# A change to a kernel

A Trainium2 kernel in raw Bass. Each change is traced through the code before it is run; then its result is given, and at the end why.

## The inputs

From the reference program:

~~~python
kernel_name = 'mk_sandwich_d1_jaxref_r8_6a6fe5'
~~~

The reference program's inputs, by name, type and shape:

~~~text
L0_attn_x: float32 [4, 512, 128]
L0_attn_w_qkv: float32 [384, 128]
L0_attn_w_out: float32 [128, 128]
L0_ffn_router_w: float32 [128, 8]
L0_ffn_w1: float32 [8, 128, 128]
L0_ffn_w2: float32 [8, 128, 128]
L0_ffn_shared_gate_up: float32 [128, 256]
L0_ffn_shared_down: float32 [128, 128]
L0_ffn_shared_gate_w: float32 [128, 1]
~~~

## The kernel

This version passes the check below. Parts that the changes do not touch are left out, as marked.

~~~python
import math
from contextlib import ExitStack
import concourse.bass as bass
from concourse import mybir
F32 = mybir.dt.float32
F32R = mybir.dt.float32r
U32 = mybir.dt.uint32
ACT = mybir.ActivationFunctionType
ALU = mybir.AluOpType
AX = mybir.AxisListType
P = 128
B, T, D = 4, 512, 128
NT = T // P
HT = NT // 2
TH = T // 2
H, HD = 16, 8
G = 4
HG = H // G
KEYS = 64
KB = NT * KEYS
KH = KB // 2
# ... lines 22 to 24 left out
VW = 32
QSCALE = float(HD) ** -0.5
# ... lines 27 to 39 stand in the diff
    return 4 + n % 2 if n < E + 2 else (2, 4, 3)[(n - E - 2) % 3]
def output_bank(m, tile=0):
    if m == (E + 1) * B - 1 and tile >= HT:
# ... lines 43 to 46 left out
def weighted(m, tiles=NT):
    b, k = m // (E + 1), m % (E + 1) - 1
    mine = [(c, j) for c in range(B) for j in range(-1, E) if scalar_k(c, j) == scalar_k(b, k)]
# ... lines 50 to 54 left out
def program(nc, x, w_qkvT, w_outT, router_w, w1, w2, gate_up, down, gate_w, xp, consts, out):
    with ExitStack() as ctx:
        def sb(name, shape, dt=F32):
            return ctx.enter_context(nc.sbuf_tensor(name, shape, dt))
# ... lines 59 to 65 stand in the diff
        xTh = sb("xTh", [P, T], F32R)
        xTl = sb("xTl", [P, T], F32R)
        wqkv_n = sb("wqkv_n", [P, 3, D])
        wqkvh = sb("wqkvh", [P, 3, D], F32R)
        wqkvl = sb("wqkvl", [P, 3, D], F32R)
        woT = sb("woT", [P, D])
        qch = sb("qch", [P, T], F32R)
        qcl = sb("qcl", [P, T], F32R)
        kch = sb("kch", [P, KB], F32R)
        kcl = sb("kcl", [P, KB], F32R)
# ... lines 76 to 86 stand in the diff
        rden = sb("rden", [P, 2, 2, H, 2])
        Y = sb("Y", [P, NT, D])
        O = sb("O", [P, 2, NT, D])
        oT = sb("oT", [P, T])
        TR = sb("TR", [P, B, NT, D])
        X3 = sb("X3", [P, NT, D])
        XH = sb("XH", [P, B, T], F32R)
        XL = sb("XL", [P, B, T], F32R)
# ... lines 95 to 119 left out
        CW = sb("CW", [P, B, NT, E])
        nmx = sb("nmx", [P, B, 3, NT])
        SG = sb("SG", [P, B, NT])
# ... lines 123 to 127 left out
        NM = sb("NM", [P, 4, B, NT])
# ... lines 129 to 131 left out
        ps = [ctx.enter_context(nc.psum_tensor(f"bank{i}", [P, 512], F32)) for i in range(8)]
        S1, S2 = ps[0:2], ps[2:4]
# ... lines 134 to 143 stand in the diff
        ld_x = [sem(f"ld_x{b}") for b in range(B)]
        ld_xp = [sem(f"ld_xp{b}") for b in range(B)]
# ... lines 146 to 152 stand in the diff
        out_v = out.rearrange("b (t p) d -> b p t d", p=P)
        def bank(t, n, w=P):
            return t[:, 0:n * w].rearrange("p (n w) -> p n w", n=n)
        def y_bank(b):
# ... lines 157 to 162 stand in the diff
            name, value = made(b, k)
            engine.wait_ge(S[name], value)
# ... lines 165 to 169 left out
        def _(sp):
            sp.dma_start(XP[:, 0, HT:NT], xp_v[0][:, HT:NT]).then_inc(ld_x0[1], 16)
            sp.dma_start(wqkv_n[:], w_qkvT.rearrange("d (c n) -> d c n", c=3)).then_inc(S["ld_wqkv"], 16)
            sp.dma_start(XP[:, 1], xp_v[1]).then_inc(ld_xp[1], 16)
            for b in range(2, B):
                sp.dma_start(XP[:, b], xp_v[b]).then_inc(ld_xp[b], 16)
            sp.dma_start(rwn[:, 0:E], router_w).then_inc(S["ld_rw"], 16)
# ... lines 177 to 191 stand in the diff
            for h in range(2):
                sp.wait_ge(S["f2"], NT * (B - 1) + HT * (h + 1))
                sp.dma_start(out_v[B - 1][:, HT * h:HT * (h + 1)],
                             FO[:, (B - 1) % 2, HT * h:HT * (h + 1)]).then_inc(stored[B - 1], 16)
            for b in range(B):
                sp.wait_ge(stored[b], 16 if b < B - 1 else 32)
        @block.gpsimd
        def _(pool):
            nc.gpsimd.memset(nhalf[:], -0.5).then_inc(S["nhalf_set"], 1)
            nc.gpsimd.memset(base[:, :, 0:E], math.e).then_inc(S["base_set"], 1)
            nc.gpsimd.memset(base[:, :, E:E + 1], 1 / math.e).then_inc(S["base_set"], 1)
            nc.gpsimd.memset(rwn[:, E + 1:RC], 0.0).then_inc(S["rwz"], 1)
            nc.gpsimd.memset(Vb[:], 0.0).then_inc(S["vzero"], 1)
            pool.wait_ge(S["vzero"], 1)
            for j in range(2):
                for u in range(2):
                    nc.gpsimd.memset(Vb[KEYS * j:KEYS * (j + 1), u, :, :, 2 * HD + j:2 * HD + j + 1],
                                     1.0).then_inc(S["vones"], 1)
            def w_low(lo, full, hi, hs_, n, signal):
                pool.wait_ge(hs_, n)
                nc.gpsimd.tensor_tensor(lo, full, hi.bitcast(F32), ALU.subtract).then_inc(signal, 1)
# ... lines 213 to 225 left out
            def powers_0(h):
                t0, t1 = HT * h, HT * (h + 1)
                pool.wait_ge(ve[0], h + 1)
                if h == 0:
                    pool.wait_ge(S["nhalf_set"], 1)
                    pool.wait_ge(S["vones"], 4)
                nc.gpsimd.tensor_tensor(RS[:, 0, 0, t0:t1], VE[:, 0, 0, t0:t1], nhalf[:, t0:t1],
                                        ALU.pow).then_inc(pw[0], 1)
            def powers(k, b):
                pool.wait_ge(ve[k], b + 2 if k == 0 else b + 1)
# ... lines 236 to 241 stand in the diff
            powers(0, 2)
            w_low(rwl[:], rwn[:], rwh[:], S["rwhs"], 1, S["rwls"])
# ... lines 244 to 277 left out
        def _(pe):
            mm, tp = nc.tensor.matmul, nc.tensor.transpose
            def warm_up(n, width, to=S1[0]):
                for _ in range(n):
                    mm(to[:, 0:width], Y[:, 0], Y[:].rearrange("p t d -> p (t d)")[:, 0:width], start=True, stop=True)
# ... lines 283 to 293 left out
            def qkv_0(h):
                pe.wait_ge(S["xh"], h + 1)
                pe.wait_ge(S["xl"], h + 1)
                if h == 0:
                    pe.wait_ge(S["wTh"], 1)
                    pe.wait_ge(S["wTl"], 1)
                t0, t1 = TH * h, TH * (h + 1)
                split3((PD, S2[1])[h][:, 0:KH], wqkvh[:, 1], wqkvl[:, 1],
                       xTh[:, t0:t1:2], xTl[:, t0:t1:2]).then_inc(S["kc"], 1)
                split3((PC, S2[0])[h][:, 0:TH], wqkvh[:, 0], wqkvl[:, 0],
# ... lines 304 to 327 stand in the diff
                    pe.wait_ge(S["xn"], NT * b + t + 1)
                    i = tp(PA[:, t * P:(t + 1) * P], XN[:, b % 2, t], ident)
                i.then_inc(S["xT_ps"], 1)
# ... lines 331 to 337 stand in the diff
                pe.wait_ge(S["kh"], b + 2)
                pe.wait_ge(S["kl"], b + 2)
                for half in range(2):
                    if half == 1:
# ... lines 342 to 361 stand in the diff
                    mm(o, xkh[:, s], wqkvh[:, 2], start=True, stop=False)
# ... lines 363 to 387 stand in the diff
                    pe.wait_ge(S["avc"], NT * b)
# ... lines 389 to 411 stand in the diff
                pe.wait_ge(S["vones"], 4)
                for half in range(2):
                    n = (b * NT + s) * 2 + half
                    pe.wait_ge(S["ex"], n + 1)
# ... lines 416 to 429 left out
            def output_T(b):
                pe.wait_ge(S["on"], 2 * (b + 1))
                for s in range(NT):
                    i = tp(PD[:, s * P:(s + 1) * P], O[:, b % 2, s], ident)
                i.then_inc(S["oT_ps"], 1)
            def project(b):
                pe.wait_ge(S["oTs"], b + 1)
# ... lines 437 to 443 stand in the diff
                    wait_weighted(pe, E - 1)
                for s in range(NT):
                    i = mm(y_bank(b)[:, s * P:(s + 1) * P], oT[:, s * P:(s + 1) * P], woT[:], start=True, stop=True)
                i.then_inc(S["y"], 1)
            def moe_in(b):
                pe.wait_ge(S["x3n"], NT * (b + 1))
# ... lines 450 to 458 left out
            def router(b):
# ... lines 460 to 463 left out
                for s in range(NT):
                    xh, xl = XH[:, b, s * P:(s + 1) * P], XL[:, b, s * P:(s + 1) * P]
# ... lines 466 to 481 left out
            select_k_0(1)
            warm_up(1, TH)
# ... lines 484 to 516 stand in the diff
                attend(i, 0)
                scores_q(i + 1, 1)
# ... lines 519 to 539 left out
                attend_T(i, 3)
            def hidden(n, wh, wl, b):
# ... lines 542 to 548 stand in the diff
                        pe.wait_ge(S["hp"], 1)
                    elif n >= 2:
                        wait_made(pe, 0, max(n - 4, -1))
                elif n < E + 5:
                    if n == E + 2:
                        pe.wait_ge(S["ex"], 8 * B)
# ... lines 555 to 604 left out
            max_T(i)
# ... lines 606 to 631 stand in the diff
            expert_o(0, 2)
# ... lines 633 to 666 left out
        def _(act):
            A = nc.scalar.activation
            act.dma_start(XP[:, 0, 0:HT], xp_v[0][:, 0:HT]).then_inc(ld_x0[0], 16)
            act.dma_start(cst[:], consts).then_inc(S["ld_cst"], 16)
            def normalise_x_0(h):
                act.wait_ge(nm[0], h + 1)
                act.wait_ge(ld_x0[h], 16)
                for t in range(HT * h, HT * (h + 1)):
                    A(XN[:, 0, t], XP[:, 0, t], ACT.Identity, scale=RS[:, 0, 0, t:t + 1],
                      bias=NM[:, 0, 0, t:t + 1]).then_inc(S["xn"], 1)
            def x_high_0(h):
                act.wait_ge(S["xT_ps"], h + 1)
                A(xTh[:, TH * h:TH * (h + 1)], (PA, PBk)[h][:, 0:TH], ACT.Copy).then_inc(S["xh"], 1)
            def k_high_0(h):
                act.wait_ge(S["kc"], h + 1)
                A(kch[:, KH * h:KH * (h + 1)], (PD, S2[1])[h][:, 0:KH], ACT.Copy).then_inc(S["kh"], 1)
# ... lines 683 to 696 stand in the diff
                act.wait_ge(ld_xp[b], 16)
                if b >= 2:
                    act.wait_ge(S["xT_ps"], b)
                for t in range(NT):
                    A(XN[:, b % 2, t], XP[:, b, t], ACT.Identity, scale=RS[:, 0, b, t:t + 1],
                      bias=NM[:, 0, b, t:t + 1]).then_inc(S["xn"], 1)
            def x_high(b):
                act.wait_ge(S["xT_ps"], b + 2)
                act.wait_ge(*((S["qc"], 2) if b == 1 else (S["kc"], b + 1)))
                act.wait_ge(S["xk"], 2 * b)
# ... lines 707 to 716 stand in the diff
                A(qch[:], PBk[:], ACT.Copy, scale=QSCALE).then_inc(S["qh"], 1)
                act.wait_ge(S["kc"], b + 2)
                act.wait_ge(S["ks_ps"], 2 * b)
                A(kch[:], PA[:, 0:KB], ACT.Copy).then_inc(S["kh"], 1)
            def o_copy(b):
                act.wait_ge(S["oT_ps"], b + 1)
# ... lines 723 to 725 left out
            def y_copy(b):
                act.wait_ge(S["y"], b + 1)
                if b >= 1:
                    act.wait_ge(S["tr"], NT * b)
                A(Y[:], bank(y_bank(b), NT), ACT.Copy).then_inc(S["yc"], 1)
            def q_rows(b, g):
# ... lines 732 to 743 stand in the diff
                    act.wait_ge(S["vones"], 4)
                if b >= 2:
                    act.wait_ge(S["pv"], NT * (b - 1))
                v = (PBk if b else PD)[:].rearrange("p (j two c) -> p j two c", two=2, c=HD)
                o = Vb[:, b % 2].rearrange("p s j c -> p (s j) c")
                for j in range(2):
                    A(o[:, :, j * HD:(j + 1) * HD], v[:, :, j], ACT.Copy,
                      scale=cst[:, C_VM + j:C_VM + j + 1]).then_inc(S["vb"], 1)
# ... lines 752 to 757 left out
            def exps(b, s, halves=(0, 1)):
                for half in halves:
                    n = (b * NT + s) * 2 + half
                    act.wait_ge(S["s2"], n + 1)
                    if n >= 4:
                        act.wait_ge(S["pv"], (n - 4) // 2 + 1)
                    A(Pr[:, n % 4], bank(S2[s2_bank(n)], 4), ACT.Exp).then_inc(S["ex"], 1)
            def normalise_3(b, tiles=range(NT)):
# ... lines 766 to 768 left out
                for t in tiles:
                    A(X3[:, t], TR[:, b, t], ACT.Identity, scale=RS[:, 2, b, t:t + 1],
                      bias=NM[:, 2, b, t:t + 1]).then_inc(S["x3n"], 1)
# ... lines 772 to 774 left out
            def router_exp(b):
                act.wait_ge(S["dl"], 2 * (b + 1))
                A(EX[:, b, :, 0:E], DL[:, b, :, 0:E], ACT.Exp).then_inc(S["ez"], 1)
                A(EX[:, b, :, E:E + 1], DL[:, b, :, E:E + 1], ACT.Exp, scale=-1.0).then_inc(S["ez"], 1)
            act.wait_ge(S["nhalf_set"], 1)
            A(warm[:], nhalf[:, 0:1], ACT.Exp)
            act.wait_ge(S["ld_wqkv"], 16)
# ... lines 782 to 808 stand in the diff
            A(rwh[:], rwn[:], ACT.Copy).then_inc(S["rwhs"], 1)
# ... lines 810 to 832 stand in the diff
                if i == 0:
                    normalise_x(2)
# ... lines 835 to 837 left out
                if p1:
                    x_high(i + 2)
                exps(i, 2)
                attended(i, 1)
                exps(i, 3)
                if p1:
# ... lines 844 to 851 stand in the diff
                    act.wait_ge(S["ld_w1"], 16)
                    A(w1h[:], w1n[:], ACT.Copy).then_inc(S["w1hs"], 1)
# ... lines 854 to 857 left out
            def tanh(k):
                n, m = (0, 0) if k < 0 else (k + 2, k + 1)
                act.wait_ge(S["h"], n + 1)
                if m == 0:
                    act.wait_ge(S["s2"], 8 * (B - 1))
                if m >= 2:
                    act.wait_ge(S["sh0"], m - 1)
                A(th[:, m % 2], ps[hidden_bank(n)][:], ACT.Tanh, scale=0.5).then_inc(S["th_s"], 1)
# ... lines 866 to 881 left out
            def weight(b, k):
# ... lines 883 to 891 left out
                for t in range(NT):
                    A(acc[:, b, t] if k < 0 else Tm[:, k // 2, t], ps[output_bank(n)][:, t * P:(t + 1) * P], ACT.Copy,
                      scale=SG[:, b, t:t + 1] if k < 0 else CW[:, b, t, k:k + 1]).then_inc(S["yb"], 1)
            def finish_out(b, t0=0, t1=NT):
# ... lines 896 to 898 left out
                for t in range(t0, t1):
                    act.wait_ge(S["f1"], NT * b + t + 1)
                    A(FO[:, b % 2, t], acc[:, b, t], ACT.Identity, bias=mh[:, b, t:t + 1]).then_inc(S["f2"], 1)
            i = B - 1
# ... lines 903 to 913 stand in the diff
            attended(i, 0)
            exps(i, 2)
            tanh(2)
# ... lines 917 to 954 left out
        def _(dve):
# ... lines 956 to 983 left out
            def k_low_0(h):
                n0, n1 = KH * h, KH * (h + 1)
                dve.wait_ge(S["kh"], h + 1)
                V.tensor_tensor(kcl[:, n0:n1], (PD, S2[1])[h][:, 0:KH], kch[:, n0:n1].bitcast(F32),
                                ALU.subtract).then_inc(S["kl"], 1)
            def q_low_0(h):
                t0, t1 = TH * h, TH * (h + 1)
                dve.wait_ge(S["qh"], h + 1)
# ... lines 992 to 1004 stand in the diff
                                       op0=ALU.mult, op1=ALU.mult).then_inc(nm[k], 1)
            def weights_low():
                dve.wait_ge(S["wTh"], 1)
                V.tensor_tensor(wqkvl[:], wqkv_n[:], wqkvh[:].bitcast(F32), ALU.subtract).then_inc(S["wTl"], 1)
# ... lines 1009 to 1011 left out
            def x_low(b):
                dve.wait_ge(S["xh"], b + 2)
                dve.wait_ge(*((S["qc"], 2) if b == 1 else (S["kc"], b + 1)))
                dve.wait_ge(S["xk"], 2 * b)
                V.tensor_tensor(xTl[:], PA[:], xTh[:].bitcast(F32), ALU.subtract).then_inc(S["xl"], 1)
            def qk_low(b):
                dve.wait_ge(S["qh"], b + 2)
                V.scalar_tensor_tensor(out=qcl[:], in0=PBk[:], scalar=QSCALE, in1=qch[:].bitcast(F32),
# ... lines 1020 to 1058 stand in the diff
                V.reciprocal(rden[:, b % 2, c], o[:, :, 2 * HD:2 * HD + 2]).then_inc(S["rd"], 1)
                dve.wait_ge(S["rd"], 2 * b + c + 1)
                V.tensor_tensor(O[:, b % 2, 2 * c:2 * c + 2].rearrange("p s (j two d) -> p (s j) two d", two=2, d=HD),
                                o[:, :, 0:2 * HD].rearrange("p j (two d) -> p j two d", two=2),
# ... lines 1063 to 1077 left out
                V.tensor_tensor(XL[:, b], x3_bank(b)[:], XH[:, b].bitcast(F32), ALU.subtract).then_inc(S["x3l"], 1)
            def route(b):
                dve.wait_ge(S["rt"], b + 1)
                V.tensor_copy(LG[:, b], bank(x3_bank(b), NT, RC)).then_inc(S["lg"], 1)
# ... lines 1082 to 1087 left out
            def route2(b):
# ... lines 1089 to 1109 left out
                half = TANH if b == 0 else 0
                for e0, e1, c in ((0, half, 0.5), (half, E, 1.0)):
                    if e1 > e0:
                        V.scalar_tensor_tensor(out=CW[:, b, :, e0:e1], in0=EQ[:, b, 0, :, e0:e1], scalar=c,
# ... lines 1114 to 1120 stand in the diff
            neg_mean_0(0)
            weights_low()
# ... lines 1123 to 1127 left out
            k_low_0(0)
            q_low_0(0)
# ... lines 1130 to 1153 stand in the diff
                    stats_x(2)
                maxima(i + 1, 1)
# ... lines 1156 to 1175 left out
                if i >= 1:
                    neg_mean(2, i - 1)
# ... lines 1178 to 1184 stand in the diff
                dve.wait_ge(S["ys"], n + 1)
                if k == 0:
# ... lines 1187 to 1234 left out
            def gated(b):
                n = (E + 2) * b + 1
                dve.wait_ge(S["h"], n + 1)
                wait_made(dve, b, -1)
                h_ = (hs0 if b == 0 else hs)[:, 3]
# ... lines 1240 to 1246 stand in the diff
            route2(i - 3)
            residual(i - 1)
# ... lines 1249 to 1301 left out
            finish(B - 1, HT, NT)
def constants():
    import numpy as np
    c = np.zeros((P, C_END), np.float32)
# ... lines 1306 to 1320 stand in the diff
    grid = np.arange(rows * SNAKE).reshape(rows, SNAKE)
    grid[1::2] = grid[1::2, ::-1]
    flat = grid.reshape(-1)
    return flat[flat < T]
_INS = ["L0_attn_x", "L0_attn_w_qkv", "L0_attn_w_out", "L0_ffn_router_w", "L0_ffn_w1", "L0_ffn_w2",
        "L0_ffn_shared_gate_up", "L0_ffn_shared_down", "L0_ffn_shared_gate_w"]
def kernel(**inputs):
    import numpy as np
    import concourse.bacc as bacc
    from concourse.bass_utils import run_bass_kernel_spmd as run
    nc = bacc.Bacc("TRN2", target_bir_lowering=False, num_devices=1)
    arrays, args = {}, []
# ... lines 1333 to 1338 stand in the diff
        arrays[f"in_{n}"] = a
        args.append(nc.dram_tensor(f"in_{n}", a.shape, mybir.dt.from_np(a.dtype), kind="ExternalInput").ap())
    out = nc.dram_tensor("out", (B, T, D), F32, kind="ExternalOutput").ap()
# ... lines 1342 to 1344 left out
~~~

## The check

Each version is built for the chip and then run in the instruction-level simulator with its race detector on. The run must end, and the outputs must be finite and agree with the reference within bounds. A version can fail by a data race, a semaphore race, a deadlock, NaN or inf, wrong values, a read of memory that it has not written, or a refusal by the build. The simulator fills memory that was never written with NaN and refuses most reads of bytes that still belong to an earlier tile. The race detector takes semaphore waits and drains, with what follows from them, as order. Queue order serves between TensorE's matmuls and transposes, except in the row-tile case below; on another engine it does not order a compute instruction's write after an earlier compute instruction's read, whatever the distance. It also counts as data races, when nothing orders them, two engines on one PSUM bank and 32-partition quadrant, reads included; two matmuls from different row tiles of one tiling mode into one bank and quadrant; and two Pool instructions in which different Q7 cores both read or both write the same 16 partitions, the cores being counted from each operand's start partition. A wait on an engine's compute instruction covers its earlier compute instructions. Most reads of SBUF or PSUM bytes last written under another tensor's name are refused, padding included.

## Change 1, to the kernel above

~~~diff
--- before.py
+++ after.py
@@ -27,13 +27,19 @@
 EPS = 1e-5
 ADDED = 4
 TANH = 4
-MROW = 96
+Q4 = P // 32
+MROW = 3 * HD
+PART = P // 2
 C_ID = 0
-C_HM = C_ID + P
-C_ONE = C_HM + HG
-C_VM = C_ONE + G * HG
+C_KM = C_ID + P
+C_KO = C_KM + 2
+C_VM = C_KO + 2
 C_IO = C_VM + 2
 C_END = C_IO + E
+SEL_Q = 0
+SEL_K = SEL_Q + 4 * P
+SEL_L = SEL_K + 4 * P
+SEL_END = SEL_L + 4 * P + HD
 def hidden_bank(n):
     if n == E + 4:
         return 1
@@ -59,7 +65,7 @@
         def sem(name):
             return ctx.enter_context(nc.semaphore(name))
         cst = sb("cst", [P, C_END])
-        sel = sb("sel", [P, G, 8, 32], F32R)
+        sel = sb("sel", [P, SEL_END], F32R)
         X = sb("X", [P, B, NT, D])
         XP = sb("XP", [P, B, NT, D])
         XN = sb("XN", [P, 2, NT, D])
@@ -76,11 +82,10 @@
         xkh = sb("xkh", [P, NT, P], F32R)
         xkl = sb("xkl", [P, NT, P], F32R)
         Qs = sb("Qs", [P, 2, G, T], F32R)
-        Ks = sb("Ks", [P, G, KB], F32R)
-        Kb = sb("Kb", [P, 2, G, NT, HG, KEYS], F32R)
+        Kb = sb("Kb", [P, 2, G, NT, 2, KEYS], F32R)
         Vb = sb("Vb", [P, 2, NT, H // 2, VW])
         AVs = sb("AVs", [P, 2, 2 * P])
-        kone = sb("kone", [P, G, HG, KEYS], F32R)
+        mrows = sb("mrows", [2 * H, T], F32R)
         negm = sb("negm", [P, 2, NT, H])
         Mq = sb("Mq", [P, 2, NT, P], F32R)
         Pr = sb("Pr", [P, 4, 4, P])
@@ -134,10 +139,10 @@
         PA, PBk = ps[4], ps[5]
         PC, PD = ps[6], ps[7]
         names = ("yz selz ld_cst ld_wqkv ld_wout ld_w1 ld_w2 ld_gu ld_dwn ld_rw "
-                 "selr kones vzero vones mzero nhalf_set base_set wTh wTl "
+                 "selr vzero vones mzero nhalf_set base_set wTh wTl "
                  "w1hs w1ls guhs guls rwhs rwls rwz "
-                 "xn xT_ps xh xl qc xk qh ql kc kh kl v_ps vb qs_ps qs_a qs_d ks_ps ks kb_d "
-                 "s1 mx mq mT_ps mev_a mev_d s2 ex pv avc at rd on oT_ps oTs y tr x3n x3T_ps x3h x3l rt lg "
+                 "xn xT_ps xh xl qc xk qh ql kc kh kl v_ps vb qs_ps qs_a qs_d ks_ps kb_a kb_d "
+                 "s1 mx mq mT_ps mev mdma s2 ex pv avc at rd on oT_ps oTs y tr x3n x3T_ps x3h x3l rt lg "
                  "nx dl ez sm pb m8 i8 eq cw sg "
                  "yc h th_s sh0 sh hp ys ya yb pa fa f1 f2 mh_s step").split()
         S = {n: sem(n) for n in names}
@@ -146,7 +151,6 @@
         st, ag, ve, pw, nm = ([sem(f"{n}{k}") for k in range(4)] for n in ("st", "ag", "ve", "pw", "nm"))
         stored = [sem(f"stored{b}") for b in range(B)]
         ld_x0 = [sem(f"ld_x0_{h}") for h in range(2)]
-        kdma = [sem(f"kdma{u}") for u in range(2)]
         ident = cst[:, C_ID:C_ID + P]
         x_v = x.rearrange("b (t p) d -> b p t d", p=P)
         xp_v = xp.rearrange("b (t p) d -> b p t d", p=P)
@@ -157,6 +161,14 @@
             return PA if b + 1 < B - 1 else S1[0]
         def x3_bank(b):
             return PA if b + 2 < B - 1 else S1[1]
+        def keys_high(g):
+            return sel[:, SEL_K + g * P:SEL_K + (g + 1) * P]
+        def keys_low(g):
+            return sel[:, SEL_L + HD + g * P:SEL_L + HD + (g + 1) * P]
+        def queries_high(g):
+            return sel[:, SEL_Q + g * P:SEL_Q + (g + 1) * P]
+        def queries_low(g):
+            return sel[:, SEL_L + g * P:SEL_L + (g + 1) * P]
         def s2_bank(n):
             return n % 2 if n < 8 * (B - 1) else 0
         def wait_made(engine, b, k):
@@ -177,15 +189,19 @@
             sp.dma_start(rwn[:, E:E + 1], gate_w).then_inc(S["ld_rw"], 16)
             sp.dma_start(gun[:], gate_up.rearrange("d (c f) -> d c f", c=2)).then_inc(S["ld_gu"], 16)
             sp.dma_start(w1n[:], w1.rearrange("e d f -> d e f")).then_inc(S["ld_w1"], 16)
+            def max_rows(b):
+                sp.wait_ge(S["mev"], b + 1)
+                for j in range(2):
+                    sp.dma_start(Qs[MROW + j:P:32, b % 2].bitcast(F32),
+                                 mrows[H * j:H * (j + 1)].bitcast(F32)).then_inc(S["mdma"], 16)
+            max_rows(0)
             sp.dma_start(w2n[:], w2.rearrange("e f d -> f e d")).then_inc(S["ld_w2"], 16)
             sp.dma_start(dwn[:], down).then_inc(S["ld_dwn"], 16)
             sp.dma_start(woT[:], w_outT).then_inc(S["ld_wout"], 16)
             for b in range(B):
                 sp.dma_start(X[:, b], x_v[b]).then_inc(ld_x[b], 16)
-            sp.wait_ge(S["kones"], 1)
-            for u in range(2):
-                for s in range(NT):
-                    sp.dma_start(Kb[MROW:P, u, :, s].bitcast(F32), kone[MROW:P].bitcast(F32)).then_inc(kdma[u], 16)
+            for b in range(1, B):
+                max_rows(b)
             for b in range(B - 1):
                 sp.wait_ge(S["f2"], NT * (b + 1))
                 sp.dma_start(out_v[b], FO[:, b % 2]).then_inc(stored[b], 16)
@@ -236,6 +252,7 @@
                 nc.gpsimd.tensor_tensor(RS[:, k, b], VE[:, k, b], nhalf[:], ALU.pow).then_inc(pw[k], 1)
             powers_0(0)
             powers_0(1)
+            nc.gpsimd.memset(Mq[:].bitcast(F32), 0.0).then_inc(S["mzero"], 1)
             powers(0, 1)
             key_columns(0)
             key_columns(1)
@@ -304,24 +321,24 @@
                        xTh[:, t0:t1], xTl[:, t0:t1]).then_inc(S["qc"], 1)
             def select_k_0(h):
                 if h == 0:
-                    pe.wait_ge(S["selr"], 2)
+                    pe.wait_ge(S["selr"], 3)
                 pe.wait_ge(S["kh"], h + 1)
                 pe.wait_ge(S["kl"], h + 1)
                 for g in range(G):
-                    o = (PA, PBk)[h][0:MROW, g * KH:(g + 1) * KH]
-                    mm(o, sel[:, g, 4:7], kch[:, KH * h:KH * (h + 1)], start=True, stop=False)
-                    i = mm(o, sel[:, g, 5:8], kcl[:, KH * h:KH * (h + 1)], start=False, stop=True)
+                    o = (PA, PBk)[h][:, g * KH:(g + 1) * KH]
+                    mm(o, keys_high(g), kch[:, KH * h:KH * (h + 1)], start=True, stop=False)
+                    i = mm(o, keys_low(g), kcl[:, KH * h:KH * (h + 1)], start=False, stop=True)
                 i.then_inc(S["ks_ps"], 1)
             def select_q_0(h, pair):
                 pe.wait_ge(S["qh"], h + 1)
                 pe.wait_ge(S["ql"], h + 1)
                 for j in range(2):
-                    o = ((PC, PD), S2)[h][pair][0:MROW, j * TH:(j + 1) * TH]
-                    mm(o, sel[:, 2 * pair + j, 0:3], qch[:, TH * h:TH * (h + 1)], start=True, stop=False)
-                    i = mm(o, sel[:, 2 * pair + j, 2:5], qcl[:, TH * h:TH * (h + 1)], start=False, stop=True)
+                    o = ((PC, PD), S2)[h][pair][:, j * TH:(j + 1) * TH]
+                    mm(o, queries_high(2 * pair + j), qch[:, TH * h:TH * (h + 1)], start=True, stop=False)
+                    i = mm(o, queries_low(2 * pair + j), qcl[:, TH * h:TH * (h + 1)], start=False, stop=True)
                 i.then_inc(S["qs_ps"], 1)
             def x_T(b):
-                pe.wait_ge(*((S["ks"], 1) if b == 1 else (S["qs_a"], 3 * b + 1)))
+                pe.wait_ge(*((S["kb_d"], 2) if b == 1 else (S["qs_a"], 3 * b)))
                 if b >= 3:
                     pe.wait_ge(S["yc"], b - 2)
                 for t in range(NT):
@@ -331,7 +348,7 @@
             def qkv(b):
                 pe.wait_ge(S["xh"], b + 2)
                 pe.wait_ge(S["xl"], b + 2)
-                pe.wait_ge(*((S["ks"], 2) if b == 1 else (S["vb"], 2 * b)))
+                pe.wait_ge(*((S["kb_a"], 2) if b == 1 else (S["vb"], 2 * b)))
                 split3(PBk[:], wqkvh[:, 0], wqkvl[:, 0], xTh[:], xTl[:]).then_inc(S["qc"], 1)
                 split3(PA[:, 0:KB], wqkvh[:, 1], wqkvl[:, 1], xTh[:, 0:T:2], xTl[:, 0:T:2]).then_inc(S["kc"], 1)
             def select_k(b):
@@ -342,20 +359,20 @@
                         pe.wait_ge(S["qh"], b + 2)
                         pe.wait_ge(S["ql"], b + 2)
                     for g in (0, 1):
-                        o = (PA, PBk)[half][0:MROW, g * KB:(g + 1) * KB]
-                        mm(o, sel[:, 2 * half + g, 4:7], kch[:], start=True, stop=False)
-                        i = mm(o, sel[:, 2 * half + g, 5:8], kcl[:], start=False, stop=True)
+                        o = (PA, PBk)[half][:, g * KB:(g + 1) * KB]
+                        mm(o, keys_high(2 * half + g), kch[:], start=True, stop=False)
+                        i = mm(o, keys_low(2 * half + g), kcl[:], start=False, stop=True)
                     i.then_inc(S["ks_ps"], 1)
             def select_q(b, g):
                 if g < 2:
-                    pe.wait_ge(S["ks"], 2 * b + g + 1)
+                    pe.wait_ge(S[("kb_a", "kb_d")[g]], 2 * b + 2)
                 else:
-                    pe.wait_ge(S["qs_a"], 3 * b + g)
-                o = (PA, PBk)[g % 2][0:MROW, :]
-                mm(o, sel[:, g, 0:3], qch[:], start=True, stop=False)
-                mm(o, sel[:, g, 2:5], qcl[:], start=False, stop=True).then_inc(S["qs_ps"], 1)
+                    pe.wait_ge(S["qs_a"], 3 * b + g - 1)
+                o = (PA, PBk)[g % 2][:]
+                mm(o, queries_high(g), qch[:], start=True, stop=False)
+                mm(o, queries_low(g), qcl[:], start=False, stop=True).then_inc(S["qs_ps"], 1)
             def values(b):
-                pe.wait_ge(*((S["qs_d"], b) if b else (S["qs_a"], 2)))
+                pe.wait_ge(S["qs_d"], b + 1)
                 pe.wait_ge(S["xk"], 2 * b + 2)
                 for s in range(NT):
                     o = (PBk if b else PD)[:, s * P:(s + 1) * P]
@@ -363,25 +380,30 @@
                     mm(o, xkh[:, s], wqkvl[:, 2], start=False, stop=False)
                     i = mm(o, xkl[:, s], wqkvh[:, 2], start=False, stop=True)
                 i.then_inc(S["v_ps"], 1)
-            def scores_q(b, s, halves=(0, 1)):
-                for half in halves:
-                    n = (b * NT + s) * 2 + half
+            def scores_q(b, s):
+                m = b * NT + s
+                if b == 0:
+                    if s % HT == 0:
+                        pe.wait_ge(S["kb_a" if s else "kb_d"], 2)
+                elif s == 0:
+                    pe.wait_ge(S["kb_a"], 2 * b + 2)
+                    pe.wait_ge(S["kb_d"], 2 * b + 2)
+                if m >= 1:
+                    pe.wait_ge(S["mx"], 2 * m)
+                for g in range(G):
                     if b == 0:
-                        pe.wait_ge(S["qs_a"], 2 * (s // HT) + half + 1)
-                        pe.wait_ge(S["kb_d"], HG * (s // HT + 1))
-                    elif half == 0:
-                        pe.wait_ge(S["qs_a"], 3 * b + 3)
-                        pe.wait_ge(S["kb_d"], HG * (b + 2))
-                    else:
-                        pe.wait_ge(S["qs_a"], 3 * b + 4)
-                        pe.wait_ge(S["qs_d"], b)
-                    if n >= 2:
-                        pe.wait_ge(S["mx"], n - 1)
-                    for j in range(2):
-                        g = 2 * half + j
-                        i = mm(S1[n % 2][:, j * 256:(j + 1) * 256], Qs[0:MROW, b % 2, g, s * P:(s + 1) * P],
-                               Kb[0:MROW, b % 2, g, s], start=True, stop=True)
-                    i.then_inc(S["s1"], 1)
+                        if s == 0 and g % 2 == 0:
+                            pe.wait_ge(S["qs_d" if g else "qs_a"], 1)
+                        if s == HT and g % 2 == 0:
+                            pe.wait_ge(S["qs_a"], 2 + g // 2)
+                    elif s == 0:
+                        pe.wait_ge(*((S["qs_a"], 3 * b + g + 1) if g < G - 1 else (S["qs_d"], b + 1)))
+                    for r in range(2):
+                        rows = slice(PART * r, PART * (r + 1))
+                        i = mm(S1[r][:, g * P:(g + 1) * P], Qs[rows, b % 2, g, s * P:(s + 1) * P],
+                               Kb[rows, b % 2, g, s], start=True, stop=True)
+                        if g == G - 1:
+                            i.then_inc(S["s1"], 1)
             def max_T(b):
                 pe.wait_ge(S["mq"], 2 * (b + 1))
                 if b >= 1:
@@ -389,23 +411,31 @@
                 for s in range(NT):
                     i = tp(PC[:, s * P:(s + 1) * P], Mq[:, b % 2, s].bitcast(F32), ident)
                 i.then_inc(S["mT_ps"], 1)
-            def scores_k(b, s, halves=(0, 1)):
-                for half in halves:
-                    n = (b * NT + s) * 2 + half
-                    pe.wait_ge(*((S["mev_d"], b + 1) if half else (S["mev_a"], 2 * b + 2)))
-                    if b < 2 and s == 0 and half == 0:
-                        pe.wait_ge(kdma[b], 16 * NT)
-                    if n >= 2:
-                        pe.wait_ge(S["ex"], n if b == B - 1 else n - 1)
-                    for j in range(4):
-                        g, pr = 2 * half + j // 2, j % 2
-                        i = mm(S2[s2_bank(n)][:, j * P:(j + 1) * P],
-                               Kb[:, b % 2, g, s, 2 * pr:2 * pr + 2],
-                               Qs[:, b % 2, g, s * P:(s + 1) * P], start=True, stop=True)
-                    i.then_inc(S["s2"], 1)
+            def key_scores(b, s, g, r):
+                rows = slice(PART * r, PART * (r + 1))
+                return mm(S2[s2_bank((b * NT + s) * 2 + r)][:, g * P:(g + 1) * P], Kb[rows, b % 2, g, s],
+                          Qs[rows, b % 2, g, s * P:(s + 1) * P], start=True, stop=True)
+            def scores_k(b, s):
+                m = b * NT + s
+                if s == 0:
+                    pe.wait_ge(S["mdma"], 32 * (b + 1))
+                if m >= 1:
+                    pe.wait_ge(S["ex"], 2 * m)
+                for g in range(G):
+                    for r in range(2):
+                        i = key_scores(b, s, g, r)
+                        if g == G - 1:
+                            i.then_inc(S["s2"], 1)
+            def scores_k_part(b, s, r):
+                if s == 0 and r == 0:
+                    pe.wait_ge(S["mdma"], 32 * (b + 1))
+                pe.wait_ge(S["ex"], (b * NT + s) * 2 + r)
+                for g in range(G):
+                    i = key_scores(b, s, g, r)
+                i.then_inc(S["s2"], 1)
             def attend(b, s):
                 if s == 0:
-                    pe.wait_ge(S["mev_a"], 2 * b + 2)
+                    pe.wait_ge(S["mev"], b + 1)
                 if NT * b + s >= 1:
                     pe.wait_ge(S["avc"], NT * b + s)
                 pe.wait_ge(S["vb"], 2 * (b + 1))
@@ -437,7 +467,7 @@
                 if b == 0:
                     pe.wait_ge(S["ld_wout"], 16)
                 if b < B - 2:
-                    pe.wait_ge(S["qs_a"], 3 * (b + 3) + 1)
+                    pe.wait_ge(S["qs_a"], 3 * (b + 3))
                 elif b < B - 1:
                     pe.wait_ge(S["mx"], 8 * B)
                 else:
@@ -484,33 +514,28 @@
             scores_q(0, 0)
             select_q_0(1, 0)
             select_q_0(1, 1)
-            x_T(1)
             values(0)
             scores_q(0, 1)
+            warm_up(2, TH, PC)
+            scores_q(0, 2)
+            x_T(1)
             warm_up(1, TH, PC)
-            scores_q(0, 2)
+            scores_q(0, 3)
             qkv(1)
-            scores_q(0, 3)
+            max_T(0)
             select_k(1)
-            warm_up(2, TH, PC)
             for i in range(B - 1):
                 p1 = i + 2 < B
-                if i == 0:
-                    max_T(i)
-                    select_q(i + 1, 0)
-                else:
-                    select_q(i + 1, 0)
+                select_q(i + 1, 0)
+                if i >= 1:
                     max_T(i)
                 select_q(i + 1, 1)
-                if i == 0:
-                    scores_k(i, 0)
                 if i >= 1:
                     output_T(i - 1)
                 select_q(i + 1, 2)
                 select_q(i + 1, 3)
-                if i >= 1:
-                    scores_k(i, 0)
                 scores_q(i + 1, 0)
+                scores_k(i, 0)
                 if i >= 1:
                     project(i - 1)
                 scores_k(i, 1)
@@ -542,7 +567,7 @@
                 if b == 0:
                     if n == 0:
                         pe.wait_ge(S["vb"], 2 * B)
-                        pe.wait_ge(S["qs_a"], 3 * B + 1)
+                        pe.wait_ge(S["qs_a"], 3 * B)
                         pe.wait_ge(S["yc"], B - 2)
                         pe.wait_ge(S["lg"], B - 3)
                     elif n == 3:
@@ -606,26 +631,26 @@
             gate(0)
             output_T(i - 1)
             moe_in(i - 2)
-            scores_k(i, 0, (0,))
             up(0)
             project(i - 1)
-            scores_k(i, 0, (1,))
+            scores_k_part(i, 0, 0)
             expert_h(0, 0)
-            scores_k(i, 1, (0,))
+            scores_k_part(i, 0, 1)
             shared_o(0)
-            scores_k(i, 1, (1,))
+            scores_k_part(i, 1, 0)
+            scores_k_part(i, 1, 1)
             expert_h(0, 1)
             attend(i, 0)
             router(i - 2)
-            scores_k(i, 2, (0,))
+            scores_k_part(i, 2, 0)
             expert_o(0, 0)
-            scores_k(i, 2, (1,))
+            scores_k_part(i, 2, 1)
             expert_h(0, 2)
             attend_T(i, 0)
             attend(i, 1)
-            scores_k(i, 3, (0,))
+            scores_k_part(i, 3, 0)
             expert_o(0, 1)
-            scores_k(i, 3, (1,))
+            scores_k_part(i, 3, 1)
             expert_h(0, 3)
             attend_T(i, 1)
             attend(i, 2)
@@ -683,14 +708,15 @@
             def q_high_0(h):
                 act.wait_ge(S["qc"], h + 1)
                 A(qch[:, TH * h:TH * (h + 1)], (PC, S2[0])[h][:, 0:TH], ACT.Copy, scale=QSCALE).then_inc(S["qh"], 1)
-            def k_rows_0(h):
-                act.wait_ge(S["ks_ps"], h + 1)
-                A(Ks[0:MROW, :, KH * h:KH * (h + 1)], (PA, PBk)[h][0:MROW, :].rearrange("p (g n) -> p g n", g=G),
-                  ACT.Copy).then_inc(S["ks"], 1)
+            def key_blocks_0():
+                act.wait_ge(S["ks_ps"], 2)
+                for a in range(2):
+                    A(Kb[:, 0, :, HT:NT, a], PBk[:].rearrange("p (g s k) -> p g s k", g=G, k=KEYS), ACT.Identity,
+                      scale=cst[:, C_KM + a:C_KM + a + 1], bias=cst[:, C_KO + a:C_KO + a + 1]).then_inc(S["kb_a"], 1)
             def q_rows_0(h, pair):
                 act.wait_ge(S["qs_ps"], 2 * h + pair + 1)
-                A(Qs[0:MROW, 0, 2 * pair:2 * pair + 2, TH * h:TH * (h + 1)],
-                  ((PC, PD), S2)[h][pair][0:MROW, :].rearrange("p (g n) -> p g n", g=2),
+                A(Qs[:, 0, 2 * pair:2 * pair + 2, TH * h:TH * (h + 1)],
+                  ((PC, PD), S2)[h][pair][:].rearrange("p (g n) -> p g n", g=2),
                   ACT.Copy).then_inc(S["qs_a"], 1)
             def normalise_x(b):
                 act.wait_ge(nm[0], b + 2)
@@ -707,10 +733,9 @@
                 A(xTh[:], PA[:], ACT.Copy).then_inc(S["xh"], 1)
             def max_rows(b):
                 act.wait_ge(S["mT_ps"], b + 1)
-                if b >= 2:
-                    act.wait_ge(S["s2"], 8 * (b - 1))
-                for g in range(2):
-                    A(Qs[MROW:P, b % 2, g], PC[MROW:P, 0:T], ACT.Copy).then_inc(S["mev_a"], 1)
+                if b >= 1:
+                    act.wait_ge(S["mdma"], 32 * b)
+                A(mrows[:], PC[0:2 * H, 0:T], ACT.Copy).then_inc(S["mev"], 1)
             def qk_high(b):
                 act.wait_ge(S["qc"], b + 2)
                 act.wait_ge(S["qs_ps"], G * b)
@@ -732,12 +757,14 @@
                 if b >= 2:
                     act.wait_ge(S["s2"], 8 * (b - 1))
                 act.wait_ge(S["qs_ps"], G * b + g + 1)
-                A(Qs[0:MROW, b % 2, g], (PA, PBk)[g % 2][0:MROW, :], ACT.Copy).then_inc(S["qs_a"], 1)
-            def k_rows(b, half):
-                act.wait_ge(S["ks_ps"], 2 * b + half + 1)
-                act.wait_ge(S["kb_d"], HG * (b + 1))
-                A(Ks[0:MROW, 2 * half:2 * half + 2], (PA, PBk)[half][0:MROW, :].rearrange(
-                    "p (g n) -> p g n", g=2), ACT.Copy).then_inc(S["ks"], 1)
+                A(Qs[:, b % 2, g], (PA, PBk)[g % 2][:], ACT.Copy).then_inc(S["qs_a"], 1)
+            def key_blocks(b):
+                act.wait_ge(S["ks_ps"], 2 * b + 1)
+                if b >= 2:
+                    act.wait_ge(S["s2"], 8 * (b - 1))
+                for a in range(2):
+                    A(Kb[:, b % 2, 0:2, :, a], PA[:].rearrange("p (g s k) -> p g s k", g=2, k=KEYS), ACT.Identity,
+                      scale=cst[:, C_KM + a:C_KM + a + 1], bias=cst[:, C_KO + a:C_KO + a + 1]).then_inc(S["kb_a"], 1)
             def v_blocks(b):
                 act.wait_ge(S["v_ps"], b + 1)
                 if b == 0:
@@ -782,27 +809,27 @@
             A(wqkvh[:], wqkv_n[:], ACT.Copy).then_inc(S["wTh"], 1)
             act.wait_ge(S["ld_cst"], 16)
             act.wait_ge(S["selz"], 1)
-            eye = ident.rearrange("p (g c) -> p g c", g=G).unsqueeze(2).to_broadcast([P, G, 2, 32])
-            A(sel[:, :, 0:2], eye, ACT.Copy).then_inc(S["selr"], 1)
-            A(sel[:, :, 4:8:2], eye, ACT.Copy).then_inc(S["selr"], 1)
+            eye = ident.rearrange("p (n d) -> p n d", d=HD)
+            pairs = eye.unsqueeze(2).to_broadcast([P, H, 2, HD])
+            def blocks(at):
+                return sel[:, at:at + 4 * P].rearrange("p (n j d) -> p n j d", j=4, d=HD)
+            A(blocks(SEL_K)[:, :, 0:4:2], pairs, ACT.Copy).then_inc(S["selr"], 1)
+            A(blocks(SEL_L)[:, :, 2], eye, ACT.Copy).then_inc(S["selr"], 1)
+            A(blocks(SEL_Q)[:, :, 0:2], pairs, ACT.Copy).then_inc(S["selr"], 1)
             normalise_x_0(0)
             x_high_0(0)
             normalise_x_0(1)
             k_high_0(0)
             q_high_0(0)
             x_high_0(1)
-            k_rows_0(0)
             k_high_0(1)
             q_high_0(1)
             q_rows_0(0, 0)
-            q_rows_0(0, 1)
-            normalise_x(1)
-            k_rows_0(1)
-            x_high(1)
+            key_blocks_0()
             q_rows_0(1, 0)
             q_rows_0(1, 1)
-            A(kone[MROW:P], cst[MROW:P, C_ONE:C_ONE + G * HG].rearrange("p (g h) -> p g h", g=G).unsqueeze(3)
-              .to_broadcast([P - MROW, G, HG, KEYS]), ACT.Copy).then_inc(S["kones"], 1)
+            normalise_x(1)
+            x_high(1)
             v_blocks(0)
             act.wait_ge(S["ld_rw"], 32)
             act.wait_ge(S["rwz"], 1)
@@ -810,23 +837,19 @@
             act.wait_ge(S["ld_gu"], 16)
             A(guh[:], gun[:], ACT.Copy).then_inc(S["guhs"], 1)
             qk_high(1)
-            k_rows(1, 0)
-            k_rows(1, 1)
+            max_rows(0)
+            key_blocks(1)
             for i in range(B - 1):
                 p1 = i + 2 < B
-                if i == 0:
+                q_rows(i + 1, 0)
+                if i >= 1:
                     max_rows(i)
-                    q_rows(i + 1, 0)
-                    q_rows(i + 1, 1)
-                    exps(i, 0)
-                    q_rows(i + 1, 2)
-                else:
-                    q_rows(i + 1, 0)
-                    max_rows(i)
-                    for g in range(1, G - 1):
-                        q_rows(i + 1, g)
+                q_rows(i + 1, 1)
+                q_rows(i + 1, 2)
+                if i >= 1:
                     o_copy(i - 1)
-                    exps(i, 0)
+                exps(i, 0)
+                if i >= 1:
                     y_copy(i - 1)
                 exps(i, 1)
                 attended(i, 0)
@@ -844,8 +867,7 @@
                     qk_high(i + 2)
                 attended(i, 2)
                 if p1:
-                    k_rows(i + 2, 0)
-                    k_rows(i + 2, 1)
+                    key_blocks(i + 2)
                 attended(i, 3)
                 if i == 0:
                     normalise_x(3)
@@ -903,11 +925,11 @@
             max_rows(i)
             tanh(-1)
             o_copy(i - 1)
-            exps(i, 0, (0,))
             x3_high(i - 2)
             y_copy(i - 1)
+            exps(i, 0, (0,))
+            tanh(0)
             exps(i, 0, (1,))
-            tanh(0)
             exps(i, 1)
             tanh(1)
             weight(0, -1)
@@ -992,13 +1014,15 @@
                 V.scalar_tensor_tensor(out=qcl[:, t0:t1], in0=(PC, S2[0])[h][:, 0:TH], scalar=QSCALE,
                                        in1=qch[:, t0:t1].bitcast(F32),
                                        op0=ALU.mult, op1=ALU.subtract).then_inc(S["ql"], 1)
-            def k_blocks_0(h, heads):
-                dve.wait_ge(S["ks"], h + 1)
-                for j in heads:
-                    V.tensor_scalar(Kb[0:MROW, 0, :, HT * h:HT * (h + 1), j],
-                                    Ks[0:MROW, :, KH * h:KH * (h + 1)].bitcast(F32)
-                                    .rearrange("p g (s k) -> p g s k", k=KEYS),
-                                    cst[0:MROW, C_HM + j:C_HM + j + 1], None, ALU.mult).then_inc(S["kb_d"], 1)
+            def key_blocks_0():
+                dve.wait_ge(S["ks_ps"], 1)
+                for a in range(2):
+                    V.tensor_scalar(Kb[:, 0, :, 0:HT, a], PA[:].rearrange("p (g s k) -> p g s k", g=G, k=KEYS),
+                                    cst[:, C_KM + a:C_KM + a + 1], cst[:, C_KO + a:C_KO + a + 1],
+                                    ALU.mult, ALU.add).then_inc(S["kb_d"], 1)
+            def q_rows_0():
+                dve.wait_ge(S["qs_ps"], 2)
+                V.tensor_copy(Qs[:, 0, 2:4, 0:TH], PD[:].rearrange("p (g n) -> p g n", g=2)).then_inc(S["qs_d"], 1)
             def neg_mean(k, b):
                 dve.wait_ge(pw[k], b + 2 if k == 0 else b + 1)
                 V.scalar_tensor_tensor(out=NM[:, k, b], in0=MV[:, k, b, :, 0], scalar=-1.0, in1=RS[:, k, b],
@@ -1020,39 +1044,34 @@
                                        op0=ALU.mult, op1=ALU.subtract).then_inc(S["ql"], 1)
                 dve.wait_ge(S["kh"], b + 2)
                 V.tensor_tensor(kcl[:], PA[:, 0:KB], kch[:].bitcast(F32), ALU.subtract).then_inc(S["kl"], 1)
-            def k_blocks(b, heads=range(HG)):
-                dve.wait_ge(S["ks"], 2 * b + 2)
+            def key_blocks(b):
+                dve.wait_ge(S["ks_ps"], 2 * b + 2)
                 if b >= 2:
                     dve.wait_ge(S["s2"], 8 * (b - 1))
-                for h in heads:
-                    V.tensor_scalar(Kb[0:MROW, b % 2, :, :, h].rearrange("p g s k -> p (g s) k"),
-                                    Ks[0:MROW].bitcast(F32).rearrange("p g (s k) -> p (g s) k", k=KEYS),
-                                    cst[0:MROW, C_HM + h:C_HM + h + 1], None, ALU.mult).then_inc(S["kb_d"], 1)
-            def max_rows(b):
-                dve.wait_ge(S["mev_a"], 2 * b + 1)
-                if b >= 2:
-                    dve.wait_ge(S["s2"], 8 * (b - 1))
-                V.tensor_copy(Qs[MROW:P, b % 2, 2:4], Qs[MROW:P, b % 2, 0:1].bitcast(F32)
-                              .to_broadcast([P - MROW, 2, T])).then_inc(S["mev_d"], 1)
+                for a in range(2):
+                    V.tensor_scalar(Kb[:, b % 2, 2:4, :, a], PBk[:].rearrange("p (g s k) -> p g s k", g=2, k=KEYS),
+                                    cst[:, C_KM + a:C_KM + a + 1], cst[:, C_KO + a:C_KO + a + 1],
+                                    ALU.mult, ALU.add).then_inc(S["kb_d"], 1)
             def q_rows(b):
                 if b >= 2:
                     dve.wait_ge(S["s2"], 8 * (b - 1))
                 dve.wait_ge(S["qs_ps"], G * b + G)
-                V.tensor_copy(Qs[0:MROW, b % 2, G - 1], PBk[0:MROW, :]).then_inc(S["qs_d"], 1)
+                V.tensor_copy(Qs[:, b % 2, G - 1], PBk[:]).then_inc(S["qs_d"], 1)
             def maxima(b, s):
                 for half in range(2):
                     n = (b * NT + s) * 2 + half
                     dve.wait_ge(S["s1"], n + 1)
-                    V.tensor_reduce(negm[:, b % 2, s, 8 * half:8 * half + 8], bank(S1[n % 2], 8, KEYS), AX.X,
+                    V.tensor_reduce(negm[:, b % 2, s, 8 * half:8 * half + 8].rearrange("p (a g) -> p g a", a=2),
+                                    S1[half][:].rearrange("p (g a k) -> p g a k", a=2, k=KEYS), AX.X,
                                     ALU.max, negate=True).then_inc(S["mx"], 1)
             def max_split(b):
                 dve.wait_ge(S["mx"], 8 * (b + 1))
                 if b == 0:
                     dve.wait_ge(S["mzero"], 1)
-                V.tensor_copy(Mq[:, b % 2, :, MROW:MROW + H], negm[:, b % 2]).then_inc(S["mq"], 1)
+                V.tensor_copy(Mq[:, b % 2, :, 0:H], negm[:, b % 2]).then_inc(S["mq"], 1)
                 dve.wait_ge(S["mq"], 2 * b + 1)
-                V.tensor_tensor(Mq[:, b % 2, :, MROW + H:P], negm[:, b % 2],
-                                Mq[:, b % 2, :, MROW:MROW + H].bitcast(F32), ALU.subtract).then_inc(S["mq"], 1)
+                V.tensor_tensor(Mq[:, b % 2, :, H:2 * H], negm[:, b % 2],
+                                Mq[:, b % 2, :, 0:H].bitcast(F32), ALU.subtract).then_inc(S["mq"], 1)
             def divide(b, c):
                 dve.wait_ge(S["at"], NT * b + 2 * c + 2)
                 o = PD[:].rearrange("p (j w) -> p j w", w=VW)
@@ -1114,7 +1133,6 @@
                                                in1=PB[:, b, :, e0:e1], op0=ALU.mult, op1=ALU.mult).then_inc(S["cw"], 1)
             V.memset(Y[:], 0.0).then_inc(S["yz"], 1)
             V.memset(sel[:].bitcast(F32), 0.0).then_inc(S["selz"], 1)
-            V.memset(Mq[:].bitcast(F32), 0.0).then_inc(S["mzero"], 1)
             for h in range(2):
                 dve.wait_ge(ld_x0[h], 16)
                 stats(0, 0, [XP[:, 0, t] for t in range(NT)], HT * h, HT * (h + 1))
@@ -1130,24 +1148,20 @@
             neg_mean(0, 1)
             x_low_0(1)
             dve.wait_ge(S["ld_cst"], 16)
-            k_blocks_0(0, (0, 1))
+            key_blocks_0()
             k_low_0(1)
             q_low_0(1)
-            k_blocks_0(0, (2, 3))
+            q_rows_0()
             maxima(0, 0)
-            k_blocks_0(1, range(HG))
             maxima(0, 1)
+            maxima(0, 2)
             x_low(1)
-            maxima(0, 2)
-            qk_low(1)
             maxima(0, 3)
             max_split(0)
-            k_blocks(1, (0, 1))
+            qk_low(1)
+            key_blocks(1)
             for i in range(B - 1):
                 p1 = i + 2 < B
-                max_rows(i)
-                if i == 0:
-                    k_blocks(1, (2, 3))
                 q_rows(i + 1)
                 maxima(i + 1, 0)
                 if i == 0:
@@ -1178,7 +1192,7 @@
                 maxima(i + 1, 3)
                 max_split(i + 1)
                 if p1:
-                    k_blocks(i + 2)
+                    key_blocks(i + 2)
                 divide(i, 1)
             def accumulate(b, k):
                 n = (E + 1) * b + k + 1
@@ -1240,7 +1254,6 @@
                 V.scalar_tensor_tensor(out=h_, in0=h_, scalar=0.5 if b == 0 else 1.0, in1=ps[hidden_bank(n)][:],
                                        op0=ALU.mult, op1=ALU.mult).then_inc(S["hp"], 1)
             i = B - 1
-            max_rows(i)
             silu_0(-1)
             x3_low(i - 2)
             gated(0)
@@ -1306,15 +1319,20 @@
     eye = np.eye(P, dtype=np.float32)
     c[:, C_ID:C_ID + P] = eye
     p = np.arange(P)
-    for h in range(HG):
-        c[:MROW, C_HM + h] = (p[:MROW] % 32) // HD == h
-    for h in range(H):
-        c[MROW:, C_ONE + h] = (p[MROW:] - MROW) % H == h
+    for a in range(2):
+        mine = p // 32 % 2 == a
+        c[:, C_KM + a] = mine
+        c[:, C_KO + a] = mine & (p % 32 // 2 == MROW // 2)
     for j in range(2):
         half = (p // KEYS == j).astype(np.float32)
         c[:, C_VM + j] = half
     c[:, C_IO:C_IO + E] = np.arange(E)
     return c
+def head_order():
+    import numpy as np
+    g, q = np.divmod(np.arange(H), Q4)
+    heads = 2 * G * (q // 2) + 2 * g + q % 2
+    return (heads[:, None] * HD + np.arange(HD)).reshape(-1)
 def snake_order():
     import numpy as np
     rows = -(-T // SNAKE)
@@ -1333,6 +1351,8 @@
     laid = dict((n, np.asarray(inputs[n])) for n in _INS)
     for n in ("L0_attn_w_qkv", "L0_attn_w_out"):
         laid[n] = laid[n].T
+    qkv = laid["L0_attn_w_qkv"].reshape(D, 3, D)
+    laid["L0_attn_w_qkv"] = np.concatenate([qkv[:, :2, head_order()], qkv[:, 2:]], 1).reshape(D, 3 * D)
     named = [(n, np.ascontiguousarray(laid[n])) for n in _INS]
     named += [("x_snake", np.ascontiguousarray(laid["L0_attn_x"][:, snake_order()])), ("consts", constants())]
     for n, a in named:
~~~

### Trace

1. Diff in order.
 - Constants: MROW becomes 24, PART 64; C_KM/C_KO replace C_HM/C_ONE; SEL_Q/K/L are laid out.
 - SBUF: `sel` becomes [P,1544]; `Kb` holds 2 key blocks, not 4; `Ks` and `kone` go; `mrows` is added.
 - Semaphores: `kb_a`, `mev`, `mdma` are added; `ks`, `kones`, `mev_a`, `mev_d`, `kdma` go.
 - SP: `max_rows(b)` is two DMAs from `mrows` into Qs rows 24+32q and 25+32q.
 - Pool: the `Mq` memset arrives.
 - PE: selectors are 128 wide; `scores_q` and `key_scores` use 64-row tiles; waits and start order change; `scores_k_part` is added.
 - ACT: `key_blocks_0`, `key_blocks`, `max_rows` into `mrows`, new orders.
 - DVE: `key_blocks_0`, `q_rows_0`, `key_blocks`, new `maxima` views; `max_rows` goes.
 - Host: constants and `head_order` for q and k.

2. Do the selectors give the three-term product? Each head position n owns 32 columns, four slots of 8. `queries_high` has the eye in slots 0,1. `queries_low` reads SEL_L, eye in slot 2. `keys_high` has slots 0,2. `keys_low` starts 8 later, so SEL_L's slot 2 appears as slot 1. Products: qh·kh, qh·kl, ql·kh. The last `keys_low(3)` ends at SEL_L+520 = SEL_END, zeroed by the memset. `selr` gets three increments and PE waits 3. Correct.

3. Slot 3: the Qs rows there are zeros until the DMA. C_KO is 1 where p%32 is 24 or 25 in the quadrants of a, so Kb rows 24, 25 are one. In `scores_q` they meet Qs zeros; in `scores_k` they meet the high and low negated maxima. Every Qs and Kb row is written whole, so nothing unwritten is read.

4. Head mapping: position n = 4g+q, head 8(q//2)+2g+q%2. Tile r holds q = 2r+a, so `key_scores` block g in bank r has heads 8r+2g+a. The old code had pair 4·half+j, heads 8·half+2j+a. These agree, so V and the attend lines stay valid. `negm` index is 8r+4a+g = 4q+g. The DMA destination runs (q, g, t) over 4×4×512 and the source row is 4q+g over 16×512: same order, same 8192 elements. Host indexing yields [D,2,128], joined with [D,1,128].

5. Can the differing DMA shapes be a problem? Partition movement is in dim 0 only on both sides, step 32 rows at the destination. The Trainium skill (DMA page) picks engines from a count dividing both patterns' slowest dims, here 4 and 16, and mentions sides split differently. No printed line rejects it; a small residue of doubt remains.

6. Row tiles and banks. `scores_q`: r=0 writes S1[0], r=1 S1[1]. `scores_k` for b<3: n%2 = r, separate banks. For b=3 both use S2[0], but `scores_k_part` waits `ex` ≥ n: 24, 25, 26, so the other tile's result was already read. Next writes to S1 wait `mx` ≥ 2m. Warm-up and projection are full-array, another mode, and the projection waits `mx` 32. The PSUM page's different-row-tile collision is not met.

7. Start. `scores_q(0,0)` waits `kb_d` 2, `qs_a` 1, `qs_d` 1; DVE reaches `q_rows_0` after `k_low_0(1)` and `q_low_0(1)`, which need ACT's halves only. s=2 waits `kb_a` 2 and `qs_a` 2 and 3. `values(0)` writes PD after `qs_d` 1, the only late reader. Warm-up to PC follows `qs_a` 1. `x_T(1)` overwrites PA after `kb_d` 2; `qkv(1)` overwrites PBk after `kb_a` 2. `x_low(1)` stands after `maxima(0,2)` and needs `x_T(1)`, whose `xn` 8 comes once `select_q_0(1,1)` was copied. No cycle: PE does `scores_q(0,3)` with `mx` 6, then `qkv(1)`.

8. Before the loop. `max_T(0)` precedes `select_k(1)` on PE; ACT has `qk_high(1)`, `max_rows(0)`, `key_blocks(1)`; DVE has `max_split(0)`, `qk_low(1)`, `key_blocks(1)`. Each wait points at an earlier item. SP stalls at mev 1 with `ld_rw`, `ld_gu`, `ld_w1` already issued; `w2`, `woT` and X are needed only later.

9. Counts. `kb_a` and `kb_d` reach 2b+2. `qs_a` is 3 after batch 0, then 3b+g+1. `select_q(1,2)` waits 4 (PA read), `select_q(1,3)` waits 5 (PBk). `x_T(2)` waits 6. `project(0)` waits 9 = `q_rows(2,2)`. `hidden` waits 12 = 3B. `values(1)` waits `qs_d` 2. All fit.

10. Does `mdma` admit a false pass? Batch b+1's DMAs need `mev` b+2, and ACT's `max_rows` waits `mdma` 32(b+1) first. So 32, 64, 96, 128 each mean both DMAs landed, and `mrows` is not overwritten early.

11. Is the Qs DMA ordered? It follows `mev`, hence `mT_ps`, hence `scores_q(b)`, which waited for all Qs writers. Batch b+2's rows wait `s2` 8(b+1), after PE's `mdma` wait. Kb rewrites wait the same `s2`. `negm` reuse for b=2: `s1` follows `max_T(0)`, which waited `mq` 2. Mq's memset is ordered through `mzero`.

12. Tail. PE: part(0,0), `expert_h(0,0)`, part(0,1), `shared_o`, part(1,0), part(1,1), `expert_h(0,1)`. ACT: exps(0,0), tanh(0), exps(0,1), exps(1), tanh(1). Part(1,1) waits `ex` 27, the first half of exps(1); tanh(1) needs `h` 4, afterwards. `y_copy(2)` precedes, and `project(2)` precedes part(0,0). `attend` waits `mev` 4. The bank of `shared_o`'s output is in left-out lines.

13. Legality and space: ACT and DVE read PSUM and write 4-byte SBUF; patterns have three free dims. `Kb` falls 16 KiB, `Ks` and `kone` 8 KiB, against about 4 KiB added.

14. Weighing: no certain fault was found. The riskiest access is the DMA into Qs rows, closed by `mdma` ≥ 32(b+1) on PE and 32b on ACT; the row-tile pair in S2[0] is closed by `ex`. The forecast is a pass, with doubt left to the unequal DMA shapes and unseen tail banks.

Verdict before the run: it passes the check (chance of passing: 82 in 100).

### Result

The version passed the check. It also gave the right result on a Trainium2 chip.

## Why change 1 passed

A near version failed with a data race:

~~~text
RaceCondition: Serialization hazard (Pool instruction with Q7 core 4 writing SBUF partitions 64-79 then Pool instruction with Q7 core 0 writing SBUF partitions 64-79): the earlier instruction is Pool instruction #10 and engine Pool is only synchronized with Pool instructions through #9 when the current instruction issues; two Q7 cores both reading, or both writing, the same 16 SBUF partitions at the same time can corrupt data and hang the Pool engine (seen on trn2 hardware). Make the Pool engine wait for the earlier instruction's completion before it issues the current one.
Earlier instruction:
[cut]
~~~

From that version to this one:

~~~diff
--- before.py
+++ after.py
@@ -219,5 +219,4 @@
             nc.gpsimd.memset(rwn[:, E + 1:RC], 0.0).then_inc(S["rwz"], 1)
             nc.gpsimd.memset(Vb[:], 0.0).then_inc(S["vzero"], 1)
-            nc.gpsimd.memset(Mq[:].bitcast(F32), 0.0).then_inc(S["mzero"], 1)
             pool.wait_ge(S["vzero"], 1)
             for j in range(2):
@@ -254,4 +253,5 @@
             powers_0(0)
             powers_0(1)
+            nc.gpsimd.memset(Mq[:].bitcast(F32), 0.0).then_inc(S["mzero"], 1)
             powers(0, 1)
             key_columns(0)
~~~

The change takes the zeroing of `Mq` from DVE and gives it to Pool. There it must fit with memsets that start at partition 64.

In `Vb[KEYS * j:KEYS * (j + 1), ...]` with j=1 the operand starts at 64, so core 0 writes 64-79. `Mq[:]` starts at 0, so core 4 writes 64-79. The message states the rule: two cores that both write the same 16 partitions need a completion wait between them. The Trainium skill's GPSIMD page agrees that consecutive Pool instructions are no barrier between cores.

In the near version the `Mq` memset stood after the `Vb` zero memset and before `pool.wait_ge(S["vzero"], 1)`. That wait covers the Pool memsets only up to the `Vb` memset, which fits "only synchronized with Pool instructions through #9". Instruction #10 is likely the `Mq` memset, and the later one a j=1 ones memset.

In the passing version the `Mq` memset follows `powers_0(0)`, whose `pool.wait_ge(S["vones"], 4)` covers all four ones memsets. The j=1 memsets still come after `vzero`, so their clash with the `Vb` zeroing is closed too. `mzero` still orders `Mq` before the DVE writes of `max_split(0)`.

The trace in hindsight. The pass was forecast from sound counts, but the place where the near version broke was not tested. Step 11 says "Mq's memset is ordered through mzero", which settles Pool against DVE but not Pool against Pool. The order against the Pool memsets at partition 64 comes from `vones` 4 in `powers_0(0)`, and no step names it.

Steps 6 and 10 close the other large risks: the two row tiles in S2[0] through `ex`, and the row DMAs through `mdma`. The result settles step 5's doubt about DMA sides of 4 and 16 rows: the build took them and the chip result was right. Step 12 left one bank to unprinted lines, and the check found no fault there. The near version on a chip: not run.

To carry over. When a full-partition memset moves to Pool beside Pool instructions whose operand starts at another partition, map cores to partitions from each start and find the completion wait or explicit drain on Pool that lies between the two, since a semaphore toward DVE alone does not supply it.
